# A change to a kernel

A Trainium2 kernel in raw Bass. Each change is traced through the code before it is run; then its result is given, and at the end why.

## The inputs

From the reference program:

~~~python
kernel_name = 'mk_seq_preln_d1_jaxref_r8_5925ab'
_drawn_inputs = setup_inputs
def setup_inputs(seed: int=0):
    np.random.seed(seed)
    _w = jnp.asarray
    def _L0_attn_setup():
        import jax, jax.numpy as jnp
        import numpy as np
        DIM = 128
        HEADS = 16
        DIM_HEAD = 64
        INNER = HEADS * DIM_HEAD
        key = jax.random.key(seed)
        kx, kqkv, kwo, kbo = jax.random.split(key, 4)
        x = jax.random.normal(kx, (4, 256, DIM), dtype=jnp.float32)
        w_qkv = jax.random.normal(kqkv, (DIM, 3 * INNER), dtype=jnp.float32) * (1.0 / np.sqrt(DIM))
        w_out = jax.random.normal(kwo, (INNER, DIM), dtype=jnp.float32) * (1.0 / np.sqrt(INNER))
        b_out = jax.random.normal(kbo, (DIM,), dtype=jnp.float32) * 0.01
        return {'x': x, 'w_qkv': w_qkv, 'w_out': w_out, 'b_out': b_out}
    _L0_attn_in = _L0_attn_setup()
    def _L0_ffn_setup():
        import jax, jax.numpy as jnp
        import numpy as np
        BLOCK = 16
        _GRID = jnp.array([0.0, 0.5, 1.0, 1.5, 2.0, 3.0, 4.0, 6.0], dtype=jnp.float32)
        _MID = jnp.array([0.25, 0.75, 1.25, 1.75, 2.5, 3.5, 5.0], dtype=jnp.float32)
        def fp4_quant_dequant(x):
            shape = x.shape
            xb = x.reshape(shape[:-1] + (shape[-1] // BLOCK, BLOCK))
            scale = jnp.max(jnp.abs(xb), axis=-1, keepdims=True) / 6.0
            scale = jnp.maximum(scale, jnp.float32(1e-12))
            xn = xb / scale
            idx = jnp.searchsorted(_MID, jnp.abs(xn))
            q = _GRID[idx] * jnp.sign(xn) * scale
            return q.reshape(shape)
        def fp4_linear(x, w):
            xq = fp4_quant_dequant(x)
            wq = fp4_quant_dequant(w)
            return jnp.einsum('bsk,nk->bsn', xq, wq)
        key = jax.random.key(seed)
        k1, k2, k3, k4 = jax.random.split(key, 4)
        H, I = (128, 352)
        x = jax.random.normal(k1, (4, 512, H), dtype=jnp.float32)
        w_gate = jax.random.normal(k2, (I, H), dtype=jnp.float32) * 0.02
        w_up = jax.random.normal(k3, (I, H), dtype=jnp.float32) * 0.02
        w_down = jax.random.normal(k4, (H, I), dtype=jnp.float32) * 0.02
        return {'x': x, 'w_gate': w_gate, 'w_up': w_up, 'w_down': w_down}
    _L0_ffn_in = _L0_ffn_setup()
    _d = {'L0_attn_x': _L0_attn_in['x'], 'L0_attn_w_qkv': _L0_attn_in['w_qkv'], 'L0_attn_w_out': _L0_attn_in['w_out'], 'L0_attn_b_out': _L0_attn_in['b_out'], 'L0_ffn_w_gate': _L0_ffn_in['w_gate'], 'L0_ffn_w_up': _L0_ffn_in['w_up'], 'L0_ffn_w_down': _L0_ffn_in['w_down']}
    _x0 = _d['L0_attn_x']
    _d['L0_attn_x'] = jax.random.normal(jax.random.fold_in(jax.random.key(seed), 1), (1, 2048, 128), dtype=_x0.dtype)
    del _x0
    return _d
def setup_inputs(seed=0):
    import zlib
    import numpy as np
    out = dict(_drawn_inputs(seed))
    spreads = {}
    factors = {'L0_attn_b_out': 5.528,
     'L0_ffn_w_gate': 5.535,
     'L0_ffn_w_up': 5.282,
     'L0_ffn_w_down': 5.296}
    for name, (base, spread) in spreads.items():
        noise = np.random.default_rng([zlib.crc32(name.encode()), seed]).standard_normal(out[name].shape)
        drawn = base * np.exp(spread * noise) if base else spread * noise
        out[name] = jnp.asarray(drawn.astype(out[name].dtype))
    for name, factor in factors.items():
        out[name] = (out[name] * factor).astype(out[name].dtype)
    return out
~~~

## The kernel

This version passes the check below. Parts that the changes do not touch are left out, as marked.

~~~python
from contextlib import ExitStack
import numpy as np
import concourse.bass as bass
from concourse import mybir
# ... lines 5 to 10 stand in the diff
P = 128
N = 2048
DIM = 128
HEADS = 16
DH = 64
FF = 352
BLOCK = 16
EPS = 1e-5
SCALE = DH ** -0.5
PAIRS = HEADS // 2
QC = 512
CHUNKS = N // QC
TQ = QC // P
STEPS = N // P
BODY = 2 * CHUNKS
UNITS = PAIRS * CHUNKS
ITERS = UNITS // BODY
SLOTS = CHUNKS * 2 * TQ
SLOTS_AT = [2, 2, 3, 2, 2, 3, 2, 2, 3, 2, 2, 3, 2, 2, 0, 0]
P_BUFS = 4
Q_BUFS = 4
POOL_TILES = 13
POOL_ADDS = POOL_TILES - 1
# ... lines 34 to 63 stand in the diff
def block_kernel(nc, x_in, w_qkv, w_out, b_out, w_gate, w_up, w_down, out):
    ctx = ExitStack()
    with ctx:
        def sb(name, shape, dt=F32, stack=ctx):
            return stack.enter_context(nc.sbuf_tensor(name, shape, dt))
        def sem(name):
            return ctx.enter_context(nc.semaphore(name))
        y = sb("y", [P, N // P, DIM])
# ... lines 72 to 88 stand in the diff
        acc_pool = sb("acc_pool", [P, 2, 2, QC], F32, attn)
        acc_dve = sb("acc_dve", [P, 2, 2, QC], F32, attn)
        o_raw = sb("o_raw", [P, 2, QC], F32, attn)
        o_norm = sb("o_norm", [P, QC], F32, attn)
        rden = sb("rden", [P, QC], F32, attn)
        ones = sb("ones", [P, DH], F32, attn)
        wqkv = [sb(f"wqkv{i}", [P, 3, P], F32, attn) for i in range(2)]
        wo = [sb(f"wo{i}", [P, DIM], F32, attn) for i in range(2)]
# ... lines 97 to 122 stand in the diff
        misc_ps = ctx.enter_context(nc.psum_tensor("misc_ps", [P, QC], F32))
        banks = [s_ps[:, 0, 0, :], s_ps[:, 0, 1, :], s_ps[:, 1, 0, :], s_ps[:, 1, 1, :],
                 mx_ps[:, 0, :], mx_ps[:, 1, :], o_ps[:, :], misc_ps[:, :]]
        x_loaded = [sem(f"x_loaded{i}") for i in range(GROUPS)]
        ffw_loaded = sem("ffw_loaded")
        bias_loaded = sem("bias_loaded")
        wqkv_loaded = [sem(f"wqkv_loaded{i}") for i in range(2)]
        wo_loaded = [sem(f"wo_loaded{i}") for i in range(2)]
        const_ready = sem("const_ready")
# ... lines 132 to 155 stand in the diff
        pool_adds = sem("pool_adds")
        dve_adds = sem("dve_adds")
        den_acc = sem("den_acc")
        o_copied = sem("o_copied")
        o_normed = sem("o_normed")
        misc_ready = sem("misc_ready")
        misc_free = sem("misc_free")
# ... lines 163 to 168 left out
        f_scale = sem("f_scale")
        f_div = sem("f_div")
        f_abs = sem("f_abs")
        f_grid = sem("f_grid")
        f_quant = sem("f_quant")
        f_xt = sem("f_xt")
        f_xt_copied = sem("f_xt_copied")
        f_gu = sem("f_gu")
        f_silu = sem("f_silu")
        f_h = sem("f_h")
        f_ht = sem("f_ht")
        f_ht_copied = sem("f_ht_copied")
        f_down = sem("f_down")
        f_out = sem("f_out")
# ... lines 183 to 186 left out
        def at(it, per_unit, w, plus=0):
            return it * (BODY * per_unit) + (w * per_unit + plus)
        def after(it, per_unit, w, plus=0):
# ... lines 190 to 202 left out
        def by_block(a):
            return a.rearrange("p (b e) -> p b e", e=BLOCK)
# ... lines 205 to 214 stand in the diff
        @block.sync
        def _(sp):
            for g in range(GROUPS):
                sp.dma_start(y[:, g * TQ:(g + 1) * TQ, :], x_rows[:, g * TQ:(g + 1) * TQ, :]) \
                    .then_inc(x_loaded[g], 16)
# ... lines 220 to 244 left out
        def _(pool):
# ... lines 246 to 262 left out
            for i in range(2):
                in_turn(pool.memset(kk[i][DH:P, :, 1, :].bitcast(F32), 0.0), pool_step)
                in_turn(pool.memset(kk[i][DH:DH + 1, :, 1, :].bitcast(F32), 1.0), zeros_ready)
            for i in range(Q_BUFS):
# ... lines 267 to 280 stand in the diff
                    for j in range(1, POOL_TILES):
                        if j == 1:
                            pool.wait_ge(den_acc, after(it, 1, w))
                        else:
                            pool.wait_ge(pool_adds, after(it, POOL_ADDS, w, j - 1))
                        pool.wait_ge(p_ready, after(it, STEPS, w, j + 1))
# ... lines 287 to 314 stand in the diff
                return act.activation(k[0:DH, h, :, c * QC:(c + 1) * QC],
                                      ps[DH * h:DH * (h + 1), :].unsqueeze(1).to_broadcast([DH, 2, QC]), ACT.Copy)
            def q_high(q, ps, h, half):
                return act.activation(q[DH * half:DH * (half + 1), h, :], ps[DH * h:DH * (h + 1), :], ACT.Copy)
            def max_row(buf, count):
                act.wait_ge(maxrow_mm, count)
# ... lines 321 to 328 stand in the diff
            for e in range(PRO_KQ):
                act.wait_ge(pro_mm, e + 1)
                ps = banks[PRO_BANKS[e]]
                if e < CHUNKS:
                    k_high(kk[0], e, ps, 0)
                    k_high(kk[0], e, ps, 1).then_inc(hi_done, 1)
                else:
# ... lines 336 to 339 left out
                    q_high(q, ps, 1, 1).then_inc(hi_done, 1)
            for c in range(CHUNKS):
                act.wait_ge(pro_mm, PRO_KQ + c + 1)
# ... lines 343 to 360 stand in the diff
                        act.wait_ge(s_ready, at(it, STEPS, w, j + 1))
                        act.wait_ge(pv_done, at(it, STEPS, w, j + 1))
# ... lines 363 to 368 stand in the diff
                            if j == 7:
                                ins.then_inc(hi_done, 1)
                        if j == 10 and not skipped("V", w, last):
                            act.wait_ge(misc_ready, misc_no(it, w, "V", last) + 1)
                            act.activation(v_quarter(vv[1 - par(w)], w % CHUNKS), misc_ps[:, :], ACT.Copy) \
                                .then_inc(misc_free, 1)
                        if j in (11, 12, 13, 14) and not skipped("Q", w, last):
                            act.wait_ge(misc_ready, misc_no(it, w, "Q", last) + 1)
                            ins = q_high(q1[(w + 2) % Q_BUFS], misc_ps[:, :], (j - 11) // 2, (j - 11) % 2)
# ... lines 378 to 381 left out
                    act.wait_ge(pv_done, at(it, STEPS, w, STEPS + P_BUFS))
                    act.wait_ge(o_normed, after(it, 1, w))
                    act.activation(o_raw[:, w % 2, :], o_ps[:, :], ACT.Copy).then_inc(o_copied, 1)
# ... lines 385 to 412 stand in the diff
                        if k >= 2:
                            act.wait_ge(f_down, k - 1)
                        for i, (_, rows) in enumerate(FF_TILES):
                            ins = act.activation(hq_t[0:rows, k % 2, i, :],
# ... lines 417 to 419 left out
        def _(dve):
            step = [0]
            def inc(ins):
                step[0] += 1
# ... lines 424 to 469 stand in the diff
                                         k[0:DH, h, 0, cols].bitcast(F32), ALU.subtract)
            def q_low(buf, ps, h):
# ... lines 472 to 486 left out
            def normalise(it, w, last):
                dve.wait_ge(misc_free, misc_no(it, w, "den", last) + START + 1)
                dve.wait_ge(o_copied, after(it, 1, w))
                dve.tensor_tensor(o_norm[:, :], o_raw[:, (w - 1) % 2, :], rden[:, :], ALU.mult).then_inc(o_normed, 1)
            def add_projection(it, w, last):
                c = (w - 1) % CHUNKS
                yc = y[:, c * TQ:(c + 1) * TQ, :]
# ... lines 494 to 509 stand in the diff
            for e in range(PRO_KQ):
                dve.wait_ge(hi_done, e + 1)
                ps = banks[PRO_BANKS[e]]
                if e < CHUNKS:
                    k_low(kk[0], e, ps, 0)
                    k_low(kk[0], e, ps, 1).then_inc(pro_lo, 1)
# ... lines 516 to 532 stand in the diff
                    ahead = not (last and w == BODY - 1)
                    sums = acc_dve[:, w % 2, :, :]
                    for j in range(STEPS):
# ... lines 536 to 544 left out
                        if j == 7 and not skipped("K", w, last):
                            dve.wait_ge(hi_done, kq_no(it, w, "K", last))
                            k_low(kk[1 - par(w)], w % CHUNKS, misc_ps[:, :], 0)
                            k_low(kk[1 - par(w)], w % CHUNKS, misc_ps[:, :], 1).then_inc(misc_free, 1)
                        if j == 8:
                            add_projection(it, w, last)
                        if j == 15 and not skipped("Q", w, last):
# ... lines 552 to 557 stand in the diff
                                              ALU.add).then_inc(dve_adds, 1)
                        if j > POOL_TILES + 1:
                            dve.wait_ge(p_ready, after(it, STEPS, w, j + 1))
                            dve.wait_ge(dve_adds, at(it, DVE_ADDS, w, j - POOL_TILES - 1 + DVE_ADDS))
                            dve.tensor_tensor(sums, sums, probs[:, j % P_BUFS, :, :], ALU.add).then_inc(dve_adds, 1)
# ... lines 563 to 610 stand in the diff
            def project(ps, weights, c):
                return pe.matmul(ps, weights, xhat_t[:, c * QC:(c + 1) * QC], start=True, stop=True)
            def project_v(ps, weights, c):
                for t in range(TQ):
                    row = (c * TQ + t) * P
                    ins = pe.matmul(ps[:, t * P:(t + 1) * P], xhat_t[:, row:row + P], weights, start=True, stop=True)
# ... lines 617 to 624 left out
            def max_scores(n, k, q):
                kq, h, t = slot_of(n)
                return pe.matmul(mx_ps[:, n % 2, :], q1[q][:, h, t * P:(t + 1) * P],
                                 k[:, h, 0, kq * QC:(kq + 1) * QC], start=True, stop=True)
# ... lines 629 to 649 left out
            for n in range(SLOTS):
                if n >= 2:
                    pe.wait_ge(mx_free, n - 1)
                max_scores(n, kk[0], 0).then_inc(mx_ready, 1)
# ... lines 654 to 675 stand in the diff
                ps = misc_ps[:, :]
                if name == "K":
                    if c == 0:
                        pe.wait_ge(wqkv_loaded[1 - par(w)], it * 16 + (w // CHUNKS + 1) * 16)
                    ins = project(ps, wqkv[1 - par(w)][:, 1, :], c)
                elif name == "V":
# ... lines 682 to 687 stand in the diff
                        ins = pe.matmul(ps[DH * h:DH * (h + 1), :], ones[:, :], acc_dve[:, (w - 1) % 2, h, :],
                                        start=True, stop=True)
                else:
                    if c == 1:
                        pe.wait_ge(wo_loaded[par(w)], it * 16 + 16)
                    pe.wait_ge(o_normed, after(it, 1, w, 1))
                    for t in range(TQ):
                        ins = pe.matmul(ps[:, t * P:(t + 1) * P], o_norm[:, t * P:(t + 1) * P], wo[par(w - 1)][:, :],
                                        start=True, stop=True)
                ins.then_inc(misc_ready, 1)
# ... lines 698 to 705 left out
            def body(it, last):
                for w in range(BODY):
                    ahead = not (last and w == BODY - 1)
                    pe.wait_ge(misc_free, misc_before(it, w, last) + START)
                    for j in range(STEPS):
# ... lines 711 to 714 left out
                        def row_maxima(slots):
                            for n in slots:
                                pe.wait_ge(mx_free, at(it, SLOTS, w + 1, n - 1))
                                if w % CHUNKS == CHUNKS - 1 and n == SLOTS - 2 * TQ:
                                    if not skipped("K", w, last):
# ... lines 720 to 727 stand in the diff
                            pe.wait_ge(negmax_ready, at(it, 1, w, 2))
                            max_rows().then_inc(maxrow_mm, 1)
                        if j == STEPS - 1 and ahead:
                            pe.wait_ge(maxrow_ready, at(it, 1, w, 2))
                            pe.wait_ge(p_ready, after(it, STEPS, w, j))
                            scores(0, kk[par(w + 1)], (w + 1) % Q_BUFS, 0).then_inc(s_ready, 1)
            with pe.Fori(0, ITERS - 1) as it:
# ... lines 735 to 741 stand in the diff
                for i, (col, rows) in enumerate(FF_TILES):
                    start = (k % TQ) * FF + col
                    ins = pe.transpose(banks[5 + k % 2][0:rows, i * P:(i + 1) * P], hq[:, g % 2, start:start + rows],
                                       ident[:, :])
                ins.then_inc(f_ht, 1)
            def down(k):
                pe.wait_ge(f_ht_copied, k + 1)
                for i, (_, rows) in enumerate(FF_TILES):
# ... lines 750 to 782 stand in the diff
def kernel(**inputs):
# ... lines 784 to 787 left out
    for name in _INS:
        a = np.ascontiguousarray(inputs[name])
        arrays[f"in_{name}"] = a
        args.append(nc.dram_tensor(f"in_{name}", a.shape, mybir.dt.from_np(a.dtype), kind="ExternalInput").ap())
# ... lines 792 to 794 left out
~~~

## The check

Each version is built for the chip and then run in the instruction-level simulator with its race detector on. The run must end, and the outputs must be finite and agree with the reference within bounds. A version can fail by a data race, a semaphore race, a deadlock, NaN or inf, wrong values, a read of memory that it has not written, or a refusal by the build. The simulator fills memory that was never written with NaN and refuses most reads of bytes that still belong to an earlier tile. The race detector takes semaphore waits and drains, with what follows from them, as order. Queue order serves between TensorE's matmuls and transposes, except in the row-tile case below; on another engine it does not order a compute instruction's write after an earlier compute instruction's read, whatever the distance. It also counts as data races, when nothing orders them, two engines on one PSUM bank and 32-partition quadrant, reads included; two matmuls from different row tiles of one tiling mode into one bank and quadrant; and two Pool instructions in which different Q7 cores both read or both write the same 16 partitions, the cores being counted from each operand's start partition. A wait on an engine's compute instruction covers its earlier compute instructions. Most reads of SBUF or PSUM bytes last written under another tensor's name are refused, padding included.

## Change 1, to the kernel above

~~~diff
--- before.py
+++ after.py
@@ -5,6 +5,7 @@
 F32 = mybir.dt.float32
 F32R = mybir.dt.float32r
 BF16 = mybir.dt.bfloat16
+I32 = mybir.dt.int32
 ACT = mybir.ActivationFunctionType
 ALU = mybir.AluOpType
 AX = mybir.AxisListType
@@ -34,30 +35,39 @@
 DVE_ADDS = STEPS - POOL_TILES - 1
 MISC_AT = {1: "den", 5: "K", 8: "proj", 9: "V", 10: "Q"}
 START = 1
+WEIGHTS_AT = {5: {5: "gate", 9: "up"}, 6: {5: "down"}}
 PRO_KQ = CHUNKS + 2
 FF_TILES = [(0, 128), (128, 128), (256, 96)]
 GROUPS = N // (TQ * P)
 PRO_BANKS = [0, 1, 2, 3, 4, 5]
 V_BANKS = [6, 7, 6, 7]
 WX = 6 * DIM + FF
-FF_ORDER = [("x", 0), ("x", 1), ("x", 2), ("h", 0), ("x", 3), ("h", 1), ("h", 2), ("h", 3)]
-PE_ORDER = [("T", 0), ("T", 1), ("gu", 0), ("T", 2), ("gu", 1), ("down", 0), ("T", 3), ("gu", 2),
-            ("down", 1), ("gu", 3), ("down", 2), ("down", 3)]
-ACT_ORDER = [("abs", 0), ("abs", 1), ("T", 0), ("abs", 2), ("T", 1), ("silu", 0), ("abs", 3), ("T", 2),
-             ("abs", 4), ("silu", 1), ("abs", 5), ("ht", 0), ("T", 3), ("silu", 2), ("abs", 6), ("ht", 1),
-             ("silu", 3), ("abs", 7), ("ht", 2), ("ht", 3)]
-FINISH_BEFORE = {6: 0, 8: 1, 9: 2}
-THRESHOLDS = [0.25, 0.75, 1.25, 1.75, 2.5, 3.5, 5.0]
+QUANTS = [("w", 0), ("x", 0), ("x", 1), ("x", 2), ("h", 0), ("x", 3), ("h", 1), ("h", 2), ("h", 3)]
+EARLY = 4
+PE_ORDER = ([("T", 0), ("gu", 0), ("gu", 1), ("proj", 0), ("gu", 2), ("gu", 3), ("T", 1), ("T", 2)]
+            + [("gu", k) for k in range(4, 8)] + [("down", 0)] + [("gu", k) for k in range(8, 12)]
+            + [("T", 3)] + [("gu", k) for k in range(12, 16)] + [("down", 1), ("down", 2), ("down", 3)])
+ACT_ORDER = ([("T", 0)] + [("silu", k) for k in range(4)] + [("T", 1), ("T", 2), ("abs", 4), ("silu", 4),
+             ("silu", 5), ("abs", 5), ("silu", 6), ("silu", 7), ("abs", 6), ("ht", 0)]
+             + [("silu", k) for k in range(8, 12)] + [("T", 3), ("abs", 7)]
+             + [("silu", k) for k in range(12, 16)] + [("abs", 8), ("ht", 1), ("ht", 2), ("ht", 3)])
+FINISH_AFTER = {6: 0, 7: 1, 8: 2}
+SPLIT = 2.0 ** 22 + 1
+BELOW = 1 - 2.0 ** -24
 def skipped(name, w, last):
     return last and ((name in ("K", "V") and w >= CHUNKS) or (name == "Q" and w >= BODY - 2))
+def misc_at(w, last):
+    uses = {j: name for j, name in MISC_AT.items() if not skipped(name, w, last)}
+    if last:
+        uses |= WEIGHTS_AT.get(w, {})
+    return dict(sorted(uses.items()))
 def misc_no(it, w, name, last):
-    order = [(v, n) for v in range(BODY) for n in MISC_AT.values() if not skipped(n, v, last)]
+    order = [(v, n) for v in range(BODY) for n in misc_at(v, last).values()]
     if last:
         order += [(BODY, "den"), (BODY, "proj")]
     return it * (BODY * len(MISC_AT)) + order.index((w, name))
 def misc_before(it, w, last):
-    order = [v for v in range(w) for n in MISC_AT.values() if not skipped(n, v, last)]
-    return it * (BODY * len(MISC_AT)) + len(order)
+    return it * (BODY * len(MISC_AT)) + sum(len(misc_at(v, last)) for v in range(w))
 def kq_no(it, w, name, last):
     order = [(v, n) for v in range(BODY) for n in ("K", "Q") if not skipped(n, v, last)]
     return it * (BODY * 2) + PRO_KQ + order.index((w, name)) + 1
@@ -72,17 +82,20 @@
         xhat_t = sb("xhat_t", [P, N])
         ident = sb("ident", [P, P])
         ident_r = sb("ident_r", [P, P], F32R)
+        wx = sb("wx", [P, WX])
         wgu_t = sb("wgu_t", [P, 2 * FF])
         wd_t = sb("wd_t", [P, 3, DIM])
         stats = sb("stats", [P, N // P, 6])
         mv = sb("mv", [P, N // P, 2])
-        rs = sb("rs", [P, 4, N // P])
+        root = sb("root", [P, 3, N // P])
         amax = sb("amax", [P, TQ * FF // BLOCK])
         bscale = sb("bscale", [P, 3, TQ * FF // BLOCK])
         binv = sb("binv", [P, 3, TQ * FF // BLOCK])
         attn = ExitStack()
-        kk = [sb(f"kk{i}", [P, 2, 2, N], F32R, attn) for i in range(2)]
-        vv = [sb(f"vv{i}", [P, STEPS, P], F32, attn) for i in range(2)]
+        kk, vv = [], []
+        for i in range(2):
+            kk.append(sb(f"kk{i}", [P, 2, 2, N], F32R, attn))
+            vv.append(sb(f"vv{i}", [P, STEPS, P], F32, attn))
         q1 = [sb(f"q1_{i}", [P, 2, QC], F32R, attn) for i in range(Q_BUFS)]
         q2 = [sb(f"q2_{i}", [P, 2, QC], F32R, attn) for i in range(Q_BUFS)]
         probs = sb("probs", [P, P_BUFS, 2, QC], F32, attn)
@@ -97,26 +110,22 @@
         bias = sb("bias", [P, DIM], F32, attn)
         part_max = sb("part_max", [P, SLOTS], F32, attn)
         neg_max = sb("neg_max", [P, 2 * TQ], F32R, attn)
-        pflat = probs[:, :, :, :].rearrange("p b h q -> p (b h q)")
-        aflat = acc_pool[:, :, :, :].rearrange("p b h q -> p (b h q)").bitcast(BF16)
         xhat = acc_dve[:, :, :, :].rearrange("p b h q -> p (b h q)")
-        wx, wn, wa = (pflat[:, i * WX:(i + 1) * WX] for i in range(3))
-        wsign, wgrid = aflat[:, 0:WX], aflat[:, WX:2 * WX]
-        attn.close()
         attn.close()
         NX, NH = TQ * DIM, TQ * FF
-        ff = ctx
-        fx = sb("fx", [P, N], F32, ff)
-        scaled = sb("scaled", [P, 2, NH], F32, ff)
-        size = sb("size", [P, 2, NH], F32, ff)
-        sign = sb("sign", [P, 2, NH], BF16, ff)
-        grid = sb("grid", [P, 2, NH], BF16, ff)
-        xq = sb("xq", [P, 2, NX], F32, ff)
-        xq_t = sb("xq_t", [P, 2, NX], F32, ff)
-        hh = sb("hh", [P, 2, NH], F32, ff)
-        hq = sb("hq", [P, 2, NH], F32, ff)
-        hq_t = sb("hq_t", [P, 2, 3, P], F32, ff)
-        silu = sb("silu", [P, 2, FF], F32, ff)
+        xq = sb("xq", [P, N])
+        fx = sb("fx", [P, NX])
+        scaled, split, sign, grid = [], [], [], []
+        for i in range(2):
+            split.append(sb(f"split{i}", [P, NH]))
+            sign.append(sb(f"sign{i}", [P, NH], BF16))
+            grid.append(sb(f"grid{i}", [P, NH], BF16))
+            scaled.append(sb(f"scaled{i}", [P, NH]))
+        xq_t = sb("xq_t", [P, N])
+        hh = sb("hh", [P, 2, NH])
+        hq = sb("hq", [P, 2, NH])
+        hq_t = sb("hq_t", [P, 2, 3, P])
+        silu = sb("silu", [P, 2, FF])
         s_ps = ctx.enter_context(nc.psum_tensor("s_ps", [P, 2, 2, QC], F32))
         mx_ps = ctx.enter_context(nc.psum_tensor("mx_ps", [P, 2, QC], F32))
         o_ps = ctx.enter_context(nc.psum_tensor("o_ps", [P, QC], F32))
@@ -132,24 +141,14 @@
         zeros_ready = sem("zeros_ready")
         wx_zeroed = sem("wx_zeroed")
         ident_r_ready = sem("ident_r_ready")
-        var_ready = sem("var_ready")
-        root_ready = sem("root_ready")
         xhat_ready = sem("xhat_ready")
         xt_ready = sem("xt_ready")
         xt_copied = sem("xt_copied")
-        wq_scale = sem("wq_scale")
-        wq_div = sem("wq_div")
-        wq_abs = sem("wq_abs")
-        wq_grid = sem("wq_grid")
-        wq_done = sem("wq_done")
-        wt_ready = sem("wt_ready")
-        wt_copied = sem("wt_copied")
         pro_mm = sem("pro_mm")
         pro_lo = sem("pro_lo")
         pro_v = sem("pro_v")
         dve_step = sem("dve_step")
         pool_step = sem("pool_step")
-        act_step = sem("act_step")
         s_ready = sem("s_ready")
         p_ready = sem("p_ready")
         pv_done = sem("pv_done")
@@ -205,10 +204,16 @@
         def each_block(a, n):
             return a.unsqueeze(2).to_broadcast([P, n, BLOCK])
         def quantised(n):
-            kind, g = FF_ORDER[n]
+            kind, g = QUANTS[n]
+            if kind == "w":
+                return wx[:, :], wx[:, :], WX
             if kind == "x":
-                return fx[:, g * NX:(g + 1) * NX], xq[:, g % 2, :], NX
+                return fx[:, :], xq[:, g * NX:(g + 1) * NX], NX
             return hh[:, g % 2, :], hq[:, g % 2, :], NH
+        def buf(n):
+            return n % 2 if n >= EARLY else 0
+        def before(n):
+            return max((m for m in range(n) if buf(m) == buf(n)), default=None)
         def v_quarter(v, c):
             return v[:, c * TQ:(c + 1) * TQ, :].rearrange("p t d -> p (t d)")
         block = ctx.enter_context(nc.Block())
@@ -267,14 +272,24 @@
                 in_turn(pool.memset(q2[i][DH:P, :, :].bitcast(F32), 0.0), zeros_ready)
             in_turn(pool.memset(o_raw[:, 1, :], 0.0), zeros_ready)
             in_turn(pool.memset(wo[1][:, :], 0.0), zeros_ready)
-            nb = WX // BLOCK
-            pool.wait_ge(wq_scale, 1)
-            pool.tensor_tensor(by_block(wn), by_block(wx), each_block(binv[:, 0, 0:nb], nb), ALU.mult) \
-                .then_inc(wq_div, 1)
             pool.sem_inc(pool_adds, START)
-            pool.wait_ge(wq_grid, 1)
-            pool.tensor_tensor(by_block(wx), by_block(wgrid), each_block(bscale[:, 0, 0:nb], nb), ALU.mult) \
-                .then_inc(wq_done, 1)
+            def over_scale(n):
+                src, _dst, width = quantised(n)
+                nb = width // BLOCK
+                pool.wait_ge(f_scale, n + 1)
+                if before(n) is not None:
+                    pool.wait_ge(f_grid, before(n) + 1)
+                pool.tensor_tensor(by_block(scaled[buf(n)][:, 0:width]), by_block(src),
+                                   each_block(binv[:, n % 3, 0:nb], nb), ALU.mult).then_inc(f_div, 1)
+            def times_scale(n):
+                kind, g = QUANTS[n]
+                _src, dst, width = quantised(n)
+                nb = width // BLOCK
+                pool.wait_ge(f_grid, n + 1)
+                if kind == "h" and g >= 2:
+                    pool.wait_ge(f_ht, TQ * (g - 1))
+                pool.tensor_tensor(by_block(dst), by_block(grid[buf(n)][:, 0:width]),
+                                   each_block(bscale[:, n % 3, 0:nb], nb), ALU.mult).then_inc(f_quant, 1)
             def body(it, last):
                 for w in range(BODY):
                     acc = acc_pool[:, w % 2, :, :]
@@ -287,28 +302,17 @@
                         first = probs[:, 0, :, :] if j == 1 else acc
                         pool.tensor_tensor(acc, first, probs[:, j % P_BUFS, :, :], ALU.add) \
                             .then_inc(pool_adds, 1)
+                        if last and w > CHUNKS and j == 3:
+                            times_scale(w - CHUNKS - 1)
+                        if last and w >= CHUNKS and j == 11:
+                            over_scale(w - CHUNKS)
             with pool.Fori(0, ITERS - 1) as it:
                 body(it, False)
             body(ITERS - 1, True)
-            for n in range(len(FF_ORDER) + 1):
-                if n < len(FF_ORDER):
-                    src, _dst, width = quantised(n)
-                    nb = width // BLOCK
-                    pool.wait_ge(f_scale, n + 1)
-                    if n >= 2:
-                        pool.wait_ge(f_abs, n - 1)
-                    pool.tensor_tensor(by_block(scaled[:, n % 2, 0:width]), by_block(src),
-                                       each_block(binv[:, n % 3, 0:nb], nb), ALU.mult).then_inc(f_div, 1)
-                if n >= 1:
-                    m = n - 1
-                    kind, g = FF_ORDER[m]
-                    _src, dst, width = quantised(m)
-                    nb = width // BLOCK
-                    pool.wait_ge(f_grid, m + 1)
-                    if g >= 2:
-                        pool.wait_ge(*((f_xt, g - 1) if kind == "x" else (f_ht, TQ * (g - 1))))
-                    pool.tensor_tensor(by_block(dst), by_block(grid[:, m % 2, 0:width]),
-                                       each_block(bscale[:, m % 3, 0:nb], nb), ALU.mult).then_inc(f_quant, 1)
+            for n in range(EARLY, len(QUANTS)):
+                over_scale(n)
+                times_scale(n - 1)
+            times_scale(len(QUANTS) - 1)
         @block.scalar
         def _(act):
             def k_high(k, c, ps, h):
@@ -321,8 +325,6 @@
                 act.activation(q2[buf][DH:DH + 1, :, :], mx_ps[DH:DH + 1, :, :], ACT.Copy).then_inc(maxrow_ready, 1)
             act.wait_ge(const_ready, 2)
             act.activation(ident_r[:, :], ident[:, :], ACT.Copy).then_inc(ident_r_ready, 1)
-            act.wait_ge(var_ready, 1)
-            act.activation(rs[:, 1, :], rs[:, 0, :], ACT.Sqrt).then_inc(root_ready, 1)
             for g in range(CHUNKS):
                 act.wait_ge(xt_ready, g + 1)
                 act.activation(xhat_t[:, g * QC:(g + 1) * QC], banks[g], ACT.Copy).then_inc(xt_copied, 1)
@@ -343,18 +345,21 @@
                 act.activation(v_quarter(vv[0], c), banks[V_BANKS[c]], ACT.Copy).then_inc(pro_v, 1)
             act.sem_inc(p_ready, START)
             act.sem_inc(o_copied, START)
-            act.wait_ge(wq_div, 1)
-            act.activation(wa, wn, ACT.Abs).then_inc(wq_abs, 1)
-            act.activation(wsign, wn, ACT.Sign).then_inc(wq_abs, 1)
             max_row(0, 1)
-            act.wait_ge(wt_ready, 1)
-            act.activation(wgu_t[:, 0:FF], banks[6][:, 0:FF], ACT.Copy).then_inc(wt_copied, 1)
-            act.wait_ge(wt_ready, 2)
-            act.activation(wgu_t[:, FF:2 * FF], banks[7][:, 0:FF], ACT.Copy).then_inc(wt_copied, 1)
-            act.wait_ge(wt_ready, 3)
-            for i, (_, rows) in enumerate(FF_TILES):
-                act.activation(wd_t[0:rows, i, :], banks[6][0:rows, i * DIM:(i + 1) * DIM], ACT.Copy) \
-                    .then_inc(wt_copied, 1)
+            def size_and_sign(n):
+                width = quantised(n)[2]
+                act.wait_ge(f_div, n + 1)
+                act.activation(sign[buf(n)][:, 0:width], scaled[buf(n)][:, 0:width], ACT.Sign)
+                act.activation(scaled[buf(n)][:, 0:width], scaled[buf(n)][:, 0:width], ACT.Abs, scale=BELOW) \
+                    .then_inc(f_abs, 1)
+            def weights_t(name):
+                if name == "down":
+                    for i, (_, rows) in enumerate(FF_TILES):
+                        ins = act.activation(wd_t[0:rows, i, :], misc_ps[0:rows, i * DIM:(i + 1) * DIM], ACT.Copy)
+                else:
+                    at0 = 0 if name == "gate" else FF
+                    ins = act.activation(wgu_t[:, at0:at0 + FF], misc_ps[:, 0:FF], ACT.Copy)
+                ins.then_inc(misc_free, 1)
             def body(it, last):
                 for w in range(BODY):
                     for j in range(STEPS):
@@ -363,6 +368,12 @@
                         act.wait_ge(*pool_free(it, w, j))
                         act.activation(probs[:, j % P_BUFS, :, :], s_ps[:, j % 2, :, :], ACT.Exp, scale=SCALE) \
                             .then_inc(p_ready, 1)
+                        if last and j - 1 in WEIGHTS_AT.get(w, {}):
+                            name = WEIGHTS_AT[w][j - 1]
+                            act.wait_ge(misc_ready, misc_no(it, w, name, last) + 1)
+                            weights_t(name)
+                        if last and w >= CHUNKS and j == 13:
+                            size_and_sign(w - CHUNKS)
                         if j in (6, 7) and not skipped("K", w, last):
                             act.wait_ge(misc_ready, misc_no(it, w, "K", last) + 1)
                             ins = k_high(kk[1 - par(w)], w % CHUNKS, misc_ps[:, :], j - 6)
@@ -385,28 +396,17 @@
             with act.Fori(0, ITERS - 1) as it:
                 body(it, False)
             body(ITERS - 1, True)
-            act.wait_ge(var_ready, 2)
-            act.activation(rs[:, 1, :], rs[:, 0, :], ACT.Sqrt).then_inc(root_ready, 1)
             for what, n in ACT_ORDER:
                 if what == "abs":
-                    width = quantised(n)[2]
-                    act.wait_ge(f_div, n + 1)
-                    if n >= 2:
-                        act.wait_ge(f_grid, n - 1)
-                    act.activation(size[:, n % 2, 0:width], scaled[:, n % 2, 0:width], ACT.Abs)
-                    act.activation(sign[:, n % 2, 0:width], scaled[:, n % 2, 0:width], ACT.Sign).then_inc(f_abs, 1)
+                    size_and_sign(n)
                 elif what == "T":
                     act.wait_ge(f_xt, n + 1)
+                    act.activation(xq_t[:, n * NX:(n + 1) * NX], banks[4], ACT.Copy).then_inc(f_xt_copied, 1)
+                elif what == "silu":
+                    act.wait_ge(f_gu, n + 1)
                     if n >= 2:
-                        act.wait_ge(f_gu, TQ * (n - 1))
-                    act.activation(xq_t[:, n % 2, :], banks[4], ACT.Copy).then_inc(f_xt_copied, 1)
-                elif what == "silu":
-                    for k in range(TQ * n, TQ * (n + 1)):
-                        act.wait_ge(f_gu, k + 1)
-                        if k >= 2:
-                            act.wait_ge(f_h, k - 1)
-                        act.activation(silu[:, k % 2, :], banks[2 * (k % 2)][:, 0:FF], ACT.Silu) \
-                            .then_inc(f_silu, 1)
+                        act.wait_ge(f_h, n - 1)
+                    act.activation(silu[:, n % 2, :], banks[2 * (n % 2)][:, 0:FF], ACT.Silu).then_inc(f_silu, 1)
                 else:
                     for k in range(TQ * n, TQ * (n + 1)):
                         act.wait_ge(f_ht, k + 1)
@@ -424,46 +424,62 @@
                 ins.then_inc(dve_step, 1)
             def settle():
                 dve.wait_ge(dve_step, step[0])
-            def layer_stats(t):
-                inc(dve.bn_stats(stats[:, t, :], y[:, t, :]))
-            def inverse_root(n):
-                settle()
-                for t in range(N // P):
+            def layer_norm(tiles, dst, ready=None):
+                t0, t1 = tiles[0], tiles[-1] + 1
+                v, r, a = root[:, 0, t0:t1], root[:, 1, t0:t1], root[:, 2, t0:t1]
+                for t in tiles:
+                    inc(dve.bn_stats(stats[:, t, :], y[:, t, :]))
+                settle()
+                for t in tiles:
                     inc(dve.bn_aggr(mv[:, t, :], stats[:, t, :]))
                 settle()
-                dve.tensor_scalar(rs[:, 0, :], mv[:, :, 1], EPS, None, ALU.add).then_inc(var_ready, 1)
-                dve.wait_ge(root_ready, n)
-                inc(dve.reciprocal(rs[:, 2, :], rs[:, 1, :]))
-                settle()
-                inc(dve.tensor_tensor(rs[:, 3, :], rs[:, 0, :], rs[:, 2, :], ALU.mult))
-                settle()
-                inc(dve.tensor_tensor(rs[:, 2, :], rs[:, 3, :], rs[:, 1, :], ALU.add))
-                settle()
-                inc(dve.tensor_scalar(rs[:, 1, :], rs[:, 2, :], 0.5, None, ALU.mult))
-                settle()
-                inc(dve.reciprocal(rs[:, 3, :], rs[:, 1, :]))
-                settle()
-            def normed(dst, t):
-                return dve.tensor_scalar(dst[:, t * DIM:(t + 1) * DIM], y[:, t, :], mv[:, t, 0:1],
-                                         rs[:, 3, t:t + 1], ALU.subtract, ALU.mult)
-            def grid_value(value, sgn, g2):
-                inc(dve.tensor_scalar(g2, value, THRESHOLDS[6], 2.0, ALU.is_gt, ALU.mult))
-                for m in (THRESHOLDS[5], THRESHOLDS[4]):
+                inc(dve.tensor_scalar(v, mv[:, t0:t1, 1], EPS, None, ALU.add))
+                settle()
+                inc(dve.tensor_scalar(a.bitcast(I32), v.bitcast(I32), 1, None, ALU.logical_shift_right))
+                settle()
+                inc(dve.tensor_scalar(r.bitcast(I32), a.bitcast(I32), -1.0, float(0x5F3759DF), ALU.mult, ALU.add))
+                for _ in range(4):
                     settle()
-                    inc(dve.scalar_tensor_tensor(g2, value, m, g2, ALU.is_gt, ALU.add))
-                settle()
-                inc(dve.tensor_scalar(g2, g2, 2.0, None, ALU.mult))
-                for m in THRESHOLDS[0:4]:
+                    inc(dve.scalar_tensor_tensor(a, v, -0.5, r, ALU.mult, ALU.mult))
                     settle()
-                    inc(dve.scalar_tensor_tensor(g2, value, m, g2, ALU.is_gt, ALU.add))
-                settle()
-                return dve.scalar_tensor_tensor(g2, g2, 0.5, sgn, ALU.mult, ALU.mult)
-            def block_scales(src, nb, b):
+                    inc(dve.tensor_tensor(a, a, r, ALU.mult))
+                    settle()
+                    inc(dve.scalar_tensor_tensor(r, a, 1.5, r, ALU.add, ALU.mult))
+                settle()
+                for i, t in enumerate(tiles):
+                    ins = dve.tensor_scalar(dst[:, i * DIM:(i + 1) * DIM], y[:, t, :], mv[:, t, 0:1],
+                                            root[:, 1, t:t + 1], ALU.subtract, ALU.mult)
+                    if ready is None:
+                        inc(ins)
+                    else:
+                        ins.then_inc(ready, 1)
+            def grid_value(n):
+                width = quantised(n)[2]
+                a, c, g = scaled[buf(n)][:, 0:width], split[buf(n)][:, 0:width], grid[buf(n)][:, 0:width]
+                dve.wait_ge(f_abs, n + 1)
+                if before(n) is not None:
+                    dve.wait_ge(f_quant, before(n) + 1)
+                inc(dve.tensor_scalar(c, a, SPLIT, SPLIT, ALU.mult, ALU.max))
+                settle()
+                inc(dve.tensor_tensor(a, c, a, ALU.subtract))
+                settle()
+                inc(dve.tensor_tensor(g, c, a, ALU.subtract))
+                settle()
+                dve.tensor_tensor(g, g, sign[buf(n)][:, 0:width], ALU.mult).then_inc(f_grid, 1)
+            def block_scales(n):
+                src, _dst, width = quantised(n)
+                nb, b = width // BLOCK, n % 3
+                if n >= 3:
+                    dve.wait_ge(f_quant, n - 2)
+                settle()
                 inc(dve.tensor_reduce(amax[:, 0:nb], by_block(src), AX.X, ALU.max, apply_absolute_value=True))
                 settle()
                 inc(dve.tensor_scalar(bscale[:, b, 0:nb], amax[:, 0:nb], 1.0 / 6.0, 1e-12, ALU.mult, ALU.max))
                 settle()
-                return dve.reciprocal(binv[:, b, 0:nb], bscale[:, b, 0:nb])
+                dve.reciprocal(binv[:, b, 0:nb], bscale[:, b, 0:nb]).then_inc(f_scale, 1)
+            def quant_x(g):
+                layer_norm(range(g * TQ, (g + 1) * TQ), fx)
+                block_scales(QUANTS.index(("x", g)))
             def k_low(k, c, ps, h):
                 cols = slice(c * QC, (c + 1) * QC)
                 return dve.tensor_tensor(k[DH:P, h, 0, cols], ps[DH * h:DH * (h + 1), :],
@@ -494,16 +510,11 @@
                 dve.wait_ge(misc_ready, misc_no(it, w, "proj", last) + 1)
                 dve.tensor_tensor(yc, yc, misc_ps[:, :].rearrange("p (t d) -> p t d", t=TQ), ALU.add) \
                     .then_inc(misc_free, 1)
-            for t in range(N // P):
-                if t % TQ == 0:
-                    dve.wait_ge(x_loaded[t // TQ], 16)
-                layer_stats(t)
-            inverse_root(1)
-            for t in range(N // P):
-                normed(xhat, t).then_inc(xhat_ready, 1)
-            dve.wait_ge(ffw_loaded, 80)
-            block_scales(wx, WX // BLOCK, 0).then_inc(wq_scale, 1)
+            for g in range(GROUPS):
+                dve.wait_ge(x_loaded[g], 16)
+            layer_norm(range(N // P), xhat, xhat_ready)
             dve.wait_ge(bias_loaded, 16)
+            dve.wait_ge(xhat_ready, N // P)
             inc(dve.tensor_tensor(y[:, :, :], y[:, :, :],
                                   bias[:, :].unsqueeze(1).to_broadcast([P, N // P, DIM]), ALU.add))
             dve.wait_ge(zeros_ready, 4 + Q_BUFS)
@@ -516,17 +527,14 @@
                 else:
                     q_low(e - CHUNKS, ps, 0)
                     q_low(e - CHUNKS, ps, 1).then_inc(pro_lo, 1)
+            dve.sem_inc(den_acc, START)
+            dve.sem_inc(o_normed, START)
+            dve.sem_inc(misc_free, START)
             dve.wait_ge(xt_ready, CHUNKS)
             dve.memset(acc_dve[:, 1, 0, :], 1.0).then_inc(den_acc, 1)
             dve.memset(acc_dve[:, 1, 1, :], 1.0).then_inc(dve_adds, DVE_ADDS)
-            dve.sem_inc(den_acc, START)
-            dve.sem_inc(o_normed, START)
-            dve.sem_inc(misc_free, START)
             for n in range(SLOTS):
                 max_slot(n, n + 1)
-                if n == SLOTS // 2:
-                    dve.wait_ge(wq_abs, 2)
-                    grid_value(wa, wsign, wgrid).then_inc(wq_grid, 1)
             neg_maximum(SLOTS)
             def body(it, last):
                 for w in range(BODY):
@@ -552,6 +560,13 @@
                             dve.wait_ge(hi_done, kq_no(it, w, "Q", last))
                             q_low((w + 2) % Q_BUFS, misc_ps[:, :], 0)
                             q_low((w + 2) % Q_BUFS, misc_ps[:, :], 1).then_inc(misc_free, 1)
+                        if last and w >= CHUNKS and j == 10:
+                            if w == CHUNKS:
+                                dve.wait_ge(ffw_loaded, 80)
+                                block_scales(0)
+                            else:
+                                dve.wait_ge(misc_free, misc_no(it, w, "proj", last) + START + 1)
+                                quant_x(w - CHUNKS - 1)
                         if j == POOL_TILES + 1:
                             dve.wait_ge(p_ready, after(it, STEPS, w, j + 1))
                             dve.tensor_tensor(sums, probs[:, (j - 1) % P_BUFS, :, :], probs[:, j % P_BUFS, :, :],
@@ -563,48 +578,35 @@
                     dve.wait_ge(pool_adds, after(it, POOL_ADDS, w, POOL_ADDS))
                     dve.wait_ge(dve_adds, at(it, DVE_ADDS, w, 2 * DVE_ADDS))
                     dve.tensor_tensor(sums, sums, acc_pool[:, w % 2, :, :], ALU.add).then_inc(den_acc, 1)
+                    if last and w >= CHUNKS:
+                        grid_value(w - CHUNKS)
             with dve.Fori(0, ITERS - 1) as it:
                 body(it, False)
             body(ITERS - 1, True)
             for t in range(TQ):
                 invert(ITERS - 1, BODY, True, t)
             normalise(ITERS - 1, BODY, True)
-            add_projection(ITERS - 1, BODY, True)
+            def hidden(g):
+                for k in range(TQ * g, TQ * (g + 1)):
+                    dve.wait_ge(f_silu, k + 1)
+                    dve.tensor_tensor(hh[:, g % 2, (k % TQ) * FF:(k % TQ + 1) * FF], silu[:, k % 2, :],
+                                      banks[2 * (k % 2) + 1][:, 0:FF], ALU.mult).then_inc(f_h, 1)
+                dve.wait_ge(f_h, TQ * (g + 1))
+                block_scales(QUANTS.index(("h", g)))
             def finish(g):
                 yg = y[:, g * TQ:(g + 1) * TQ, :]
                 dve.wait_ge(f_down, TQ * (g + 1))
                 dve.tensor_tensor(yg, yg, banks[7].rearrange("p (t d) -> p t d", t=TQ), ALU.add).then_inc(f_out, 1)
+            hidden(0)
+            add_projection(ITERS - 1, BODY, True)
             dve.wait_ge(misc_free, misc_no(ITERS - 1, BODY, "proj", True) + START + 1)
-            for t in range(N // P):
-                layer_stats(t)
-            inverse_root(2)
-            for t in range(N // P):
-                inc(normed(fx, t))
-            settle()
-            for n in range(len(FF_ORDER) + 1):
-                if n in FINISH_BEFORE:
-                    finish(FINISH_BEFORE[n])
-                if n < len(FF_ORDER):
-                    kind, g = FF_ORDER[n]
-                    src, _dst, width = quantised(n)
-                    if kind == "h":
-                        for k in range(TQ * g, TQ * (g + 1)):
-                            dve.wait_ge(f_silu, k + 1)
-                            dve.tensor_tensor(src[:, (k % TQ) * FF:(k % TQ + 1) * FF], silu[:, k % 2, :],
-                                              banks[2 * (k % 2) + 1][:, 0:FF], ALU.mult).then_inc(f_h, 1)
-                        dve.wait_ge(f_h, TQ * (g + 1))
-                    if n >= 3:
-                        dve.wait_ge(f_quant, n - 2)
-                    block_scales(src, width // BLOCK, n % 3).then_inc(f_scale, 1)
-                if n >= 1:
-                    m = n - 1
-                    width = quantised(m)[2]
-                    dve.wait_ge(f_abs, m + 1)
-                    if m >= 2:
-                        dve.wait_ge(f_quant, m - 1)
-                    grid_value(size[:, m % 2, 0:width], sign[:, m % 2, 0:width], grid[:, m % 2, 0:width]) \
-                        .then_inc(f_grid, 1)
-            finish(FINISH_BEFORE[len(FF_ORDER) + 1])
+            for n in range(EARLY + 1, len(QUANTS) + 1):
+                if n < len(QUANTS):
+                    kind, g = QUANTS[n]
+                    quant_x(g) if kind == "x" else hidden(g)
+                grid_value(n - 1)
+                if n - 1 in FINISH_AFTER:
+                    finish(FINISH_AFTER[n - 1])
             finish(GROUPS - 1)
         @block.tensor
         def _(pe):
@@ -654,22 +656,9 @@
             pe.wait_ge(ident_r_ready, 1)
             pe.wait_ge(negmax_ready, 1)
             max_rows().then_inc(maxrow_mm, 1)
-            pe.wait_ge(wq_done, 1)
-            pe.wait_ge(pro_v, CHUNKS)
-            for k in range(2):
-                for i, (row, rows) in enumerate(FF_TILES):
-                    ins = pe.transpose(banks[6 + k][:, row:row + rows], wx[0:rows, (3 * k + i) * DIM:(3 * k + i + 1) * DIM],
-                                       ident[0:rows, 0:rows])
-                ins.then_inc(wt_ready, 1)
-            pe.wait_ge(wt_copied, 1)
-            for i, (row, rows) in enumerate(FF_TILES):
-                ins = pe.transpose(banks[6][0:rows, i * DIM:(i + 1) * DIM], wx[:, 6 * DIM + row:6 * DIM + row + rows],
-                                   ident[:, :])
-            ins.then_inc(wt_ready, 1)
             pe.wait_ge(maxrow_ready, 1)
             scores(0, kk[0], 0, 0).then_inc(s_ready, 1)
-            pe.wait_ge(wt_copied, 2 + len(FF_TILES))
-            max_scores(0, kk[0], 0).then_inc(pv_done, P_BUFS)
+            pe.sem_inc(pv_done, P_BUFS)
             def misc(name, it, w, last):
                 c = w % CHUNKS
                 pe.wait_ge(misc_free, misc_no(it, w, name, last) + START)
@@ -682,6 +671,15 @@
                     ins = project_v(ps, wqkv[1 - par(w)][:, 2, :], c)
                 elif name == "Q":
                     ins = project(ps, wqkv[par(w + 2)][:, 0, :], (w + 2) % CHUNKS)
+                elif name == "down":
+                    for i, (row, rows) in enumerate(FF_TILES):
+                        ins = pe.transpose(ps[0:rows, i * DIM:(i + 1) * DIM], wx[:, 6 * DIM + row:6 * DIM + row + rows],
+                                           ident[:, :])
+                elif name in ("gate", "up"):
+                    pe.wait_ge(f_quant, 1)
+                    for i, (row, rows) in enumerate(FF_TILES):
+                        col = (i if name == "gate" else 3 + i) * DIM
+                        ins = pe.transpose(ps[:, row:row + rows], wx[0:rows, col:col + DIM], ident[0:rows, 0:rows])
                 elif name == "den":
                     pe.wait_ge(den_acc, after(it, 1, w, 1))
                     for h in range(2):
@@ -720,8 +718,8 @@
                                         pe.wait_ge(misc_free, misc_no(it, w, "K", last) + START + 1)
                                 max_scores(n, kk[par(w + 1)], (w + 1) % Q_BUFS).then_inc(mx_ready, 1)
                         row_maxima(slots[:2])
-                        if j in MISC_AT and not skipped(MISC_AT[j], w, last):
-                            misc(MISC_AT[j], it, w, last)
+                        if j in misc_at(w, last):
+                            misc(misc_at(w, last)[j], it, w, last)
                         weighted(it, w, j)
                         row_maxima(slots[2:])
                         if j == STEPS - 2 and ahead:
@@ -735,7 +733,6 @@
                 body(it, False)
             body(ITERS - 1, True)
             misc("den", ITERS - 1, BODY, True)
-            misc("proj", ITERS - 1, BODY, True)
             def transpose_h(k, g):
                 if k >= 2:
                     pe.wait_ge(f_ht_copied, k - 1)
@@ -750,33 +747,35 @@
                     ins = pe.matmul(banks[7][:, (k % TQ) * DIM:(k % TQ + 1) * DIM], hq_t[0:rows, k % 2, i, :],
                                     wd_t[0:rows, i, :], start=(i == 0), stop=(i == len(FF_TILES) - 1))
                 ins.then_inc(f_down, 1)
-            pe.wait_ge(misc_free, misc_no(ITERS - 1, BODY, "proj", True) + START + 1)
-            for what, g in PE_ORDER:
+            for what, n in PE_ORDER:
                 if what == "T":
-                    pe.wait_ge(f_quant, FF_ORDER.index(("x", g)) + 1)
-                    if g:
-                        pe.wait_ge(f_xt_copied, g)
+                    pe.wait_ge(f_quant, QUANTS.index(("x", n)) + 1)
+                    if n:
+                        pe.wait_ge(f_xt_copied, n)
                     for t in range(TQ):
-                        ins = pe.transpose(banks[4][:, t * P:(t + 1) * P], xq[:, g % 2, t * DIM:(t + 1) * DIM],
-                                           ident[:, :])
+                        row = (n * TQ + t) * DIM
+                        ins = pe.transpose(banks[4][:, t * P:(t + 1) * P], xq[:, row:row + DIM], ident[:, :])
                     ins.then_inc(f_xt, 1)
                 elif what == "gu":
-                    pe.wait_ge(f_xt_copied, g + 1)
-                    for k in range(TQ * g, TQ * (g + 1)):
-                        if k >= 2:
-                            pe.wait_ge(f_h, k - 1)
-                        for i in range(2):
-                            ins = pe.matmul(banks[2 * (k % 2) + i][:, 0:FF], xq_t[:, g % 2, (k % TQ) * P:(k % TQ + 1) * P],
-                                            wgu_t[:, i * FF:(i + 1) * FF], start=True, stop=True)
-                        ins.then_inc(f_gu, 1)
+                    pe.wait_ge(f_xt_copied, n // TQ + 1)
+                    if n >= 2:
+                        pe.wait_ge(f_h, n - 1)
+                    for i in range(2):
+                        ins = pe.matmul(banks[2 * (n % 2) + i][:, 0:FF], xq_t[:, n * P:(n + 1) * P],
+                                        wgu_t[:, i * FF:(i + 1) * FF], start=True, stop=True)
+                    ins.then_inc(f_gu, 1)
+                elif what == "proj":
+                    misc("proj", ITERS - 1, BODY, True)
                 else:
-                    pe.wait_ge(f_quant, FF_ORDER.index(("h", g)) + 1)
-                    if g:
-                        pe.wait_ge(f_out, g)
-                    transpose_h(TQ * g, g)
-                    for k in range(TQ * g, TQ * (g + 1)):
-                        if k + 1 < TQ * (g + 1):
-                            transpose_h(k + 1, g)
+                    pe.wait_ge(f_quant, QUANTS.index(("h", n)) + 1)
+                    if n == 0:
+                        pe.wait_ge(misc_free, misc_no(ITERS - 1, BODY, "proj", True) + START + 1)
+                    else:
+                        pe.wait_ge(f_out, n)
+                    transpose_h(TQ * n, n)
+                    for k in range(TQ * n, TQ * (n + 1)):
+                        if k + 1 < TQ * (n + 1):
+                            transpose_h(k + 1, n)
                         down(k)
 _INS = ["L0_attn_x", "L0_attn_w_qkv", "L0_attn_w_out", "L0_attn_b_out", "L0_ffn_w_gate", "L0_ffn_w_up",
         "L0_ffn_w_down"]
~~~

### Trace

**Step 1. The hunks in order.**
- Constants: `I32`, `WEIGHTS_AT`, `QUANTS`, `EARLY = 4`, new `PE_ORDER`/`ACT_ORDER`, `SPLIT`, `BELOW`, and `misc_at`, which feeds `misc_no` and `misc_before`.
- Buffers: `wx` becomes its own tensor. `root` replaces `rs`, and `kk`/`vv` are allocated interleaved. The `wn`, `wa`, `wsign`, `wgrid` views go. `xq`, `fx`, `split*`, `sign*`, `grid*`, `scaled*`, `xq_t`, `hh`, `hq`, `hq_t`, `silu` lie over attention memory. `size` is gone.
- Semaphores: the `wq_*`, `wt_*`, `var_ready`, `root_ready`, `act_step` set is removed.
- Helpers: `quantised`, `buf`, `before`.
- Pool: `over_scale` and `times_scale`, partly inside the last body.
- ScalarE: `size_and_sign`, `weights_t`, and a reordered tail.
- VectorE: `layer_norm` with an integer seed, a four-operation `grid_value`, `block_scales`, moved `START` increments, and a new tail.
- TensorE: weight transposes move into `misc`, `pv_done` starts by `sem_inc`, the `pro_v` wait goes, and the tail is per tile.

**Step 2. Overlay on attention memory.** Bytes from the attention base: `kk0` 0–32768, `vv0` to 40960, `kk1` to 73728, `vv1` to 81920. New tensors: `xq` 0–8192, `fx` to 10240, `split0` to 15872, `sign0` to 18688, `grid0` to 21504, `scaled0` to 27136, `split1` to 32768, `sign1` to 35584, `grid1` to 38400, `scaled1` to 44032, `xq_t` to 52224, `hh` to 63488, `hq` to 74752, `hq_t` to 77824, `silu` to 80640. Does early work hit live data? `buf(n)` is 0 for n < 4, so early work stays below 27136, inside `kk0`. Units 4–7 of the last body should use `kk1` (`par` is not printed). The first early write is `over_scale(0)` at w=4, j=11, after Pool waits for `p_ready` of step 12 of unit 4. Those probabilities follow unit 4's scores, hence unit 3's reads of `kk0`. The K writes are skipped from w=4. ScalarE writes `xq_t` only after its last `pv_done` wait. This overlay holds.

**Step 3. Removed waits.** The dropped TensorE block held `pe.wait_ge(pro_v, CHUNKS)`. Can the first "den" matmul overwrite bank 7 before the V copy leaves it? ScalarE issues the V copies before `max_row(0, 1)`, and TensorE still has `pe.wait_ge(maxrow_ready, 1)`. A wait on an engine's compute instruction covers its earlier compute instructions, so banks 6, 7 and `vv0` are ordered.

**Step 4. Moved `START` increments.** `den_acc` becomes 1 by `sem_inc`, then 2 by the memset of `acc_dve[:, 1, 0, :]`. Unit 0's "den" waits for 2 but also reads `acc_dve[:, 1, 1, :]`, whose memset increments `dve_adds`. What covers that second memset? TensorE already waited for `mx_free` and `negmax_ready`, which VectorE produces after both memsets. That closes it. Overwriting `xhat` still follows `dve.wait_ge(xt_ready, CHUNKS)`.

**Step 5. Misc numbering.** For w=5 of the last body, `misc_at` gives 1 den, 5 gate, 8 proj, 9 up, 10 Q. For w=6 it gives 1 den, 5 down, 8 proj. For w=7 it gives den and proj. ScalarE picks up gate at j=6, up at j=10 and down at j=6, each with one `misc_free` increment. Could gate deadlock? It waits for `f_quant` 1, which is `times_scale(0)` on Pool at w=5, j=3. That needs `grid_value(0)` at the end of w=4, then `size_and_sign(0)` at w=4, j=13, then `over_scale(0)` at j=11, then `block_scales(0)` at j=10. Each precedes TensorE's step 5 of unit 5, so no cycle appears.

**Step 6. Layer norm.** Each dependent pair has `settle()` between. The shift and the seed run on int32 views. The seed arithmetic is fp32 and so rounded, but four Newton steps repair a rough seed. The bias add to `y` waits for `xhat_ready` 16, covering the earlier reads of `y`. No conflict appears here.

**Step 7. Grid values.** For a < 1, `c` is 2^22+1 and `c - a` rounds to steps of 0.5. Above 1, the split leaves two significant bits: 1, 1.5, 2, 3, 4, 6. `BELOW` pushes ties down. The subtract into `a` is a single instruction in place, and `settle()` stands before each next operation. The values agree with the grid.

**Step 8. ScalarE size and sign.** First call, n=0 at w=4, j=13, width 1120:
`act.wait_ge(f_div, n + 1)`
`act.activation(sign[buf(n)][:, 0:width], scaled[buf(n)][:, 0:width], ACT.Sign)`
`act.activation(scaled[buf(n)][:, 0:width], scaled[buf(n)][:, 0:width], ACT.Abs, scale=BELOW)`.
The Sign instruction reads bytes 21504 to 25984 of the overlay. The Abs instruction writes the same bytes. Is anything between them? Sign has no `.then_inc` and the next line has no wait. The `f_div` wait is before both, and `f_abs` is raised only by Abs. Strict FIFO issue on ScalarE is not completion: under the stated check, queue order outside TensorE does not order a write after an earlier read. The removed version wrote Abs into `size`, leaving `scaled` untouched, so the pair had no such conflict. Each later call repeats it: n=1 to 3 in the last body, width 512, and n=4 to 8 in the tail, widths 512 or 1408.

**Step 9. Can another engine's semaphore close it?** A closing order must make Abs wait for Sign. Sign signals nobody, and no ScalarE wait stands between the two. Abs reading and writing one buffer within itself is harmless; the read by the preceding instruction is what lies open. It therefore stays unordered on every schedule.

**Step 10. Remaining places, briefly.** Pool rewriting `scaled[buf(n)]` waits for `f_grid` of `before(n)`, after VectorE's last use. VectorE writing `grid` waits for `f_quant` of `before(n)`. In the tail, gate/up tile n ≥ 2 waits for `f_h` n-1 before reusing its banks. The first tail transpose into bank 4 follows the attention waits on `mx_ps`. "down" for group 0 waits until the projection has left bank 7. The new persistent `wx` costs 4480 bytes; printed tensors total near 190000 of about 212992, so space is not in danger on what is printed.

**Step 11. Forecast.** The one certain fault is the read of `scaled` by Sign followed by the write of `scaled` by Abs, with no wait between, met first in unit 4 of the last body. Nothing earlier was found that would stop the build or poison a value. A refusal of the int32 shift or seed forms is a smaller risk, since the Trainium skill does not say how the builder treats them. The expected result is a data race report on `scaled0`.

Verdict before the run: it fails with a data race (chance of passing: 6 in 100).

### Result

The version passed the check.

## Why change 1 passed

A near version failed with a data race:

~~~text
RaceCondition: Single-core race (core 0)
WRITE(y) without proper synchronization with prior op READ(y) which is DVE instruction #48, but this WRITE is only synchronized with DVE instructions through #47.
Prior Instruction I-3314 : DVE TensorScalarPtr wait:S[dve_step]>=47 out=[dt.float32@acc_dve_set:[[2048, 128], [1, 128]]] in=[dt.float32@y_set:[[2048, 128], [1, 128]], dt.float32@mv_set:[[32, 128], [1, 1]], dt.float32@root_set+16:[[48, 128], [1, 1]]] op0=AluOpType.subtract reverse0=False op1=AluOpType.mult reverse1=False apply_transpose=False is_tensor_scalar_addr=False is_scalar_tensor_tensor=False is_tensor_tensor_scan=False negate_second_output=False  update:S[xhat_ready]++1
[cut]
~~~

From that version to this one:

~~~diff
--- before.py
+++ after.py
@@ -112,5 +112,4 @@
         neg_max = sb("neg_max", [P, 2 * TQ], F32R, attn)
         xhat = acc_dve[:, :, :, :].rearrange("p b h q -> p (b h q)")
-        attn.close()
         attn.close()
         NX, NH = TQ * DIM, TQ * FF
@@ -516,4 +515,5 @@
             layer_norm(range(N // P), xhat, xhat_ready)
             dve.wait_ge(bias_loaded, 16)
+            dve.wait_ge(xhat_ready, N // P)
             inc(dve.tensor_tensor(y[:, :, :], y[:, :, :],
                                   bias[:, :].unsqueeze(1).to_broadcast([P, N // P, DIM]), ALU.add))
@@ -528,10 +528,10 @@
                     q_low(e - CHUNKS, ps, 0)
                     q_low(e - CHUNKS, ps, 1).then_inc(pro_lo, 1)
+            dve.sem_inc(den_acc, START)
+            dve.sem_inc(o_normed, START)
+            dve.sem_inc(misc_free, START)
             dve.wait_ge(xt_ready, CHUNKS)
             dve.memset(acc_dve[:, 1, 0, :], 1.0).then_inc(den_acc, 1)
             dve.memset(acc_dve[:, 1, 1, :], 1.0).then_inc(dve_adds, DVE_ADDS)
-            dve.sem_inc(den_acc, START)
-            dve.sem_inc(o_normed, START)
-            dve.sem_inc(misc_free, START)
             for n in range(SLOTS):
                 max_slot(n, n + 1)
~~~

The easiest place to break is the start. `layer_norm(range(N // P), xhat, xhat_ready)` ends with 16 instructions that read `y`, each raising `xhat_ready`. The next VectorE compute instruction writes all of `y` with the bias added. `dve.wait_ge(bias_loaded, 16)` waits for a DMA and orders nothing on VectorE. `dve.wait_ge(xhat_ready, N // P)` makes the add wait for all 16 reads.

The near version lacks that wait. Its message names `TensorScalarPtr`, which reads `y_set` and updates `xhat_ready`, against a `WRITE(y)` synchronised only through DVE #47. The message as printed does not show that write, but the bias add is the first write of `y` that VectorE issues after these reads, and the near version differs there by exactly the missing wait. The rule is the check's: outside TensorE, queue order does not order a write after an earlier read. In the kernel before this change, `block_scales(wx, ...)` stood between these reads and the bias add; its `settle()` calls waited on VectorE instructions later than the reads, which covered them.

The moved `sem_inc` lines put `START` before the memset increment of `den_acc`; what the old order would report is not run. The dropped second `attn.close()` likely does nothing.

The trace in hindsight. Steps 8 and 9 went wrong. They took the Sign read and the Abs write of `scaled[buf(n)]` as a certain race "on every schedule". The printed code has no wait between them, so that observation stands, but the run reported nothing. Step 9 assumed that the detector must flag every such pair. Step 11 repeated this as "the one certain fault", and the verdict rested on it. Why it did not is not shown by the printed lines or the message. One visible difference from the near version's pair is that Sign reads exactly the access pattern that Abs reads and writes, while the bias add covers more than each `y[:, t, :]`; that this matters is a guess, not run. The Trainium skill's PSUM page calls the ScalarE queue strict FIFO, and the simulator pass settles nothing about the chip.

Step 6 did reach the decisive line, `dve.wait_ge(xhat_ready, N // P)`, and closed it correctly, but gave it no weight. The other numbers recounted, such as bytes 21504 to 25984 and the `misc_at` orders, hold.

To carry over. When a VectorE helper's final instructions signal a dedicated semaphore instead of the step counter, check that an in-place write of their input waits for that semaphore's full count or for a later VectorE compute instruction, or follows an explicit drain; a DMA wait like `bias_loaded` between them does not order it.
